# A change to a kernel

A Trainium2 kernel in Tile for eight cores. Each change is traced through the code before it is run; then its result is given, and at the end why.

## The reference

~~~python
import numpy as np
import jax
import jax.numpy as jnp
def _softmax(x, axis=-1):
    return jax.nn.softmax(x, axis=axis)
def _gelu(x):
    return jax.nn.gelu(x, approximate=True)
def _silu(x):
    return jax.nn.silu(x)
def _sigmoid(x):
    return jax.nn.sigmoid(x)
def _layernorm(x, axis=-1, eps=1e-05):
    m = jnp.mean(x, axis=axis, keepdims=True)
    v = jnp.var(x, axis=axis, keepdims=True)
    return (x - m) / jnp.sqrt(v + eps)
def _scatter_add(tgt, idx, src, axis=0):
    return tgt.at[idx].add(src)
def _segment_sum(src, seg, n):
    return jax.ops.segment_sum(src, seg, n)
kernel_name = 'mk_recurrent_d1_jaxref_r8_442af5'
def setup_float32(seed: int=0):
    np.random.seed(seed)
    _w = jnp.asarray
    def _L0_attn_setup():
        import jax, jax.numpy as jnp
        import numpy as np
        B, T, D = (1, 256, 512)
        H, G = (32, 8)
        HD = D // H
        REP = H // G
        KV_DIM = 2 * HD * G
        key = jax.random.key(0)
        k0, k1, k2, k3 = jax.random.split(key, 4)
        x = jax.random.normal(k0, (B, T, D), dtype=jnp.float32)
        Wq = jax.random.normal(k1, (D, D), dtype=jnp.float32) * 0.02
        Wkv = jax.random.normal(k2, (D, KV_DIM), dtype=jnp.float32) * 0.02
        Wo = jax.random.normal(k3, (D, D), dtype=jnp.float32) * 0.02
        bo = jnp.zeros((D,), dtype=jnp.float32)
        return {'x': x, 'Wq': Wq, 'Wkv': Wkv, 'Wo': Wo, 'bo': bo}
    _L0_attn_in = _L0_attn_setup()
    def _L0_ffn_setup():
        import jax, jax.numpy as jnp
        import numpy as np
        D_MODEL = 512
        D_HIDDEN = 1376
        RANK = 16
        BATCH, SEQ = (2, 256)
        def _matmul_lora(x, w, a, b, scale=1.0):
            out = jnp.einsum('bsd,hd->bsh', x, w)
            out = out + jnp.einsum('bsr,hr->bsh', jnp.einsum('bsd,rd->bsr', x, a), b) * scale
            return out
        key = jax.random.key(0)
        ks = jax.random.split(key, 10)
        s = 0.02
        return {'x': jax.random.normal(ks[0], (BATCH, SEQ, D_MODEL), jnp.float32), 'gate_w': jax.random.normal(ks[1], (D_HIDDEN, D_MODEL), jnp.float32) * s, 'up_w': jax.random.normal(ks[2], (D_HIDDEN, D_MODEL), jnp.float32) * s, 'down_w': jax.random.normal(ks[3], (D_MODEL, D_HIDDEN), jnp.float32) * s, 'gate_a': jax.random.normal(ks[4], (RANK, D_MODEL), jnp.float32) * s, 'gate_b': jax.random.normal(ks[5], (D_HIDDEN, RANK), jnp.float32) * s, 'up_a': jax.random.normal(ks[6], (RANK, D_MODEL), jnp.float32) * s, 'up_b': jax.random.normal(ks[7], (D_HIDDEN, RANK), jnp.float32) * s, 'down_a': jax.random.normal(ks[8], (RANK, D_HIDDEN), jnp.float32) * s, 'down_b': jax.random.normal(ks[9], (D_MODEL, RANK), jnp.float32) * s}
    _L0_ffn_in = _L0_ffn_setup()
    _d = {'L0_attn_x': _L0_attn_in['x'], 'L0_attn_Wq': _L0_attn_in['Wq'], 'L0_attn_Wkv': _L0_attn_in['Wkv'], 'L0_attn_Wo': _L0_attn_in['Wo'], 'L0_attn_bo': _L0_attn_in['bo'], 'L0_ffn_gate_w': _L0_ffn_in['gate_w'], 'L0_ffn_up_w': _L0_ffn_in['up_w'], 'L0_ffn_down_w': _L0_ffn_in['down_w'], 'L0_ffn_gate_a': _L0_ffn_in['gate_a'], 'L0_ffn_gate_b': _L0_ffn_in['gate_b'], 'L0_ffn_up_a': _L0_ffn_in['up_a'], 'L0_ffn_up_b': _L0_ffn_in['up_b'], 'L0_ffn_down_a': _L0_ffn_in['down_a'], 'L0_ffn_down_b': _L0_ffn_in['down_b']}
    _x0 = _d['L0_attn_x']
    _d['L0_attn_x'] = jax.random.normal(jax.random.fold_in(jax.random.key(0), 1), (2, 1024, 512), dtype=_x0.dtype)
    del _x0
    return _d
def reference_float32(L0_attn_x, L0_attn_Wq, L0_attn_Wkv, L0_attn_Wo, L0_attn_bo, L0_ffn_gate_w, L0_ffn_up_w, L0_ffn_down_w, L0_ffn_gate_a, L0_ffn_gate_b, L0_ffn_up_a, L0_ffn_up_b, L0_ffn_down_a, L0_ffn_down_b):
    def _L0_attn_ref(x, Wq, Wkv, Wo, bo):
        import jax, jax.numpy as jnp
        import numpy as np
        B, T, D = (1, 256, 512)
        H, G = (32, 8)
        HD = D // H
        REP = H // G
        KV_DIM = 2 * HD * G
        b, t, d = x.shape
        q = jnp.dot(x, Wq).reshape(b, t, H, HD).transpose(0, 2, 1, 3)
        kv = jnp.dot(x, Wkv).reshape(b, t, G, 2, HD).transpose(2, 3, 0, 1, 4)
        k, v = (kv[:, 0], kv[:, 1])
        k = jnp.broadcast_to(k[:, :, None], (G, b, REP, t, HD)).reshape(b, H, t, HD)
        v = jnp.broadcast_to(v[:, :, None], (G, b, REP, t, HD)).reshape(b, H, t, HD)
        scores = jnp.einsum('bhqd,bhkd->bhqk', q, k)
        causal = jnp.triu(jnp.ones((t, t), dtype=bool), 1)
        scores = jnp.where(causal[None, None], -jnp.inf, scores)
        weights = jax.nn.softmax(scores * (1.0 / HD ** 0.5), axis=-1)
        ctx = jnp.einsum('bhqk,bhkd->bhqd', weights, v)
        ctx = ctx.transpose(0, 2, 1, 3).reshape(b, t, d)
        return jnp.dot(ctx, Wo) + bo
    def _L0_ffn_ref(x, gate_w, up_w, down_w, gate_a, gate_b, up_a, up_b, down_a, down_b):
        import jax, jax.numpy as jnp
        import numpy as np
        D_MODEL = 512
        D_HIDDEN = 1376
        RANK = 16
        BATCH, SEQ = (2, 256)
        def _matmul_lora(x, w, a, b, scale=1.0):
            out = jnp.einsum('bsd,hd->bsh', x, w)
            out = out + jnp.einsum('bsr,hr->bsh', jnp.einsum('bsd,rd->bsr', x, a), b) * scale
            return out
        gate = _matmul_lora(x, gate_w, gate_a, gate_b)
        up = _matmul_lora(x, up_w, up_a, up_b)
        hidden = jax.nn.silu(gate) * up
        out = _matmul_lora(hidden, down_w, down_a, down_b)
        return out
    x = L0_attn_x
    xn = _layernorm(x, axis=-1)
    s = _L0_attn_ref(xn, L0_attn_Wq, L0_attn_Wkv, L0_attn_Wo, L0_attn_bo)
    g = _silu(_L0_ffn_ref(xn, L0_ffn_gate_w, L0_ffn_up_w, L0_ffn_down_w, L0_ffn_gate_a, L0_ffn_gate_b, L0_ffn_up_a, L0_ffn_up_b, L0_ffn_down_a, L0_ffn_down_b))
    x = x + s * g
    return x
_drawn_inputs = setup_float32
def setup_float32(seed=0):
    import zlib
    import numpy as np
    out = dict(_drawn_inputs(seed))
    spreads = {'L0_attn_bo': (0.0, 0.8)}
    factors = {'L0_attn_Wq': 8.0,
     'L0_attn_Wkv': 8.0,
     'L0_attn_Wo': 8.0,
     'L0_ffn_gate_w': 8.0,
     'L0_ffn_up_w': 8.0,
     'L0_ffn_down_w': 8.0,
     'L0_ffn_gate_a': 8.0,
     'L0_ffn_gate_b': 8.0,
     'L0_ffn_up_a': 8.0,
     'L0_ffn_up_b': 8.0,
     'L0_ffn_down_a': 8.0,
     'L0_ffn_down_b': 8.0}
    for name, (base, spread) in spreads.items():
        noise = np.random.default_rng([zlib.crc32(name.encode()), seed]).standard_normal(out[name].shape)
        drawn = base * np.exp(spread * noise) if base else spread * noise
        out[name] = jnp.asarray(drawn.astype(out[name].dtype))
    for name, factor in factors.items():
        out[name] = (out[name] * factor).astype(out[name].dtype)
    return out
def setup_inputs():
    return {k: jnp.asarray(v).astype(jnp.bfloat16) for k, v in setup_float32(0).items()}
def reference(**inputs):
    out = reference_float32(**{k: v.astype(jnp.float32) for k, v in inputs.items()})
    return jax.tree.map(lambda v: v.astype(jnp.bfloat16), out)
~~~

## The kernel

This version passes the check below.

~~~python
import concourse.bass as bass
import concourse.tile as tile
from concourse import mybir
BF = mybir.dt.bfloat16
F16 = mybir.dt.float16
F32 = mybir.dt.float32
ALU = mybir.AluOpType
ACTF = mybir.ActivationFunctionType
PSUM = bass.MemoryType.PSUM
D = 512
HID = 1376
SH = HID // 8
RANK = 16
NT = 11
SBW = 2 * 4 * SH + NT * 64
SHIFT = 320.0
EPS = 1e-5
GROUPS = [list(range(8))]
def input_shard_spec():
    return {}
def hw(t):
    return 128 if t < 10 else HID - 1280
def kernel(tc: tile.TileContext, ins: dict, outs: list) -> None:
    nc = tc.nc
    ins = {k: v[:] for k, v in ins.items()}
    x = ins["L0_attn_x"]
    out = outs[0][:]
    pid = nc.partition_id()
    c = pid % 4
    b = pid // 4
    with (
        tc.tile_pool(name="const", bufs=1) as cp,
        tc.tile_pool(name="work", bufs=2) as wp,
        tc.tile_pool(name="pp", bufs=6) as pp,
        tc.tile_pool(name="ps_s", bufs=2, space=PSUM) as ps_s,
        tc.tile_pool(name="ps_a", bufs=2, space=PSUM) as ps_a,
        tc.tile_pool(name="ps_m", bufs=2, space=PSUM) as ps_m,
        tc.manual_schedule(),
    ):
        ve, ac, gp, pe = nc.vector, nc.scalar, nc.gpsimd, nc.tensor
        xown = cp.tile([128, 2, 512], BF, name="xown")
        xv = x.rearrange("b (t i f) d -> b f i t d", t=2, i=128, f=4)
        nc.sync.dma_start(out=xown[:, 0, :], in_=xv[bass.ds(b, 1), bass.ds(c, 1), :, 0, :])
        ac.dma_start(out=xown[:, 1, :], in_=xv[bass.ds(b, 1), bass.ds(c, 1), :, 1, :])
        wkv = cp.tile([128, 4, 256], BF, name="wkv")
        nc.sync.dma_start(out=wkv[:], in_=ins["L0_attn_Wkv"].rearrange("(k p) n -> p k n", p=128))
        wq = cp.tile([128, 4, 512], BF, name="wq")
        ac.dma_start(out=wq[:], in_=ins["L0_attn_Wq"].rearrange("(k p) n -> p k n", p=128))
        gw, ga, gb = {}, {}, {}
        for n in ("gate", "up"):
            gw[n] = cp.tile([86, 2, 512], BF, name=f"{n}w")
            ga[n] = cp.tile([16, 512], BF, name=f"{n}a")
            gb[n] = cp.tile([86, 2, 16], BF, name=f"{n}b")
        dw = cp.tile([64, HID], BF, name="dw")
        da = cp.tile([16, HID], BF, name="da")
        db = cp.tile([64, 16], BF, name="db")
        wo = cp.tile([128, 8, 512], BF, name="wo")
        def fsl(n):
            return ins[n][bass.ds(pid * SH, SH), :].rearrange("(f p) d -> p f d", p=86)
        for n in ("gate", "up"):
            nc.sync.dma_start(out=gb[n][:], in_=fsl(f"L0_ffn_{n}_b"))
            ac.dma_start(out=ga[n][:], in_=ins[f"L0_ffn_{n}_a"])
        nc.sync.dma_start(out=db[:], in_=ins["L0_ffn_down_b"][bass.ds(pid * 64, 64), :])
        for n in ("gate", "up"):
            nc.sync.dma_start(out=gw[n][:], in_=fsl(f"L0_ffn_{n}_w"))
        nc.sync.dma_start(out=dw[:], in_=ins["L0_ffn_down_w"][bass.ds(pid * 64, 64), :])
        nc.sync.dma_start(out=da[:], in_=ins["L0_ffn_down_a"])
        ones_f = cp.tile([128, 128], F32, name="ones_f")
        ident_f = cp.tile([128, 128], F32, name="ident_f")
        id16 = cp.tile([128, 128], F16, name="id16")
        idb = cp.tile([128, 128], BF, name="idb")
        epst = cp.tile([128, 1], F32, name="epst")
        rowi = cp.tile([128, 1], F32, name="rowi")
        mrow = cp.tile([128, 4, 32], F32, name="mrow")
        ve.memset(ones_f[:], 1.0)
        ve.memset(epst[:], EPS)
        gp.affine_select(
            out=ident_f[:], in_=ones_f[:], pattern=[[-1, 128]], compare_op=ALU.is_equal,
            fill=0.0, base=0, channel_multiplier=1,
        )
        for g in range(4):
            gp.iota(
                rowi[32 * g : 32 * g + 32, :], pattern=[[0, 1]], base=0, channel_multiplier=1,
                allow_small_or_imprecise_dtypes=True,
            )
        for g in range(4):
            gp.iota(
                mrow[32 * g : 32 * g + 32, :, :], pattern=[[1, 4], [4, 32]], base=-g, channel_multiplier=-4,
                allow_small_or_imprecise_dtypes=True,
            )
        ve.memset(wo[:], 0.0)
        wkvv = wkv[:].rearrange("p k (h g a e) -> p k h g a e", h=2, g=4, a=2)
        wk2 = cp.tile([128, 4, 4, 2, 16], BF, name="wk2")
        wv2 = cp.tile([128, 4, 2, 4, 16], BF, name="wv2")
        wq2 = cp.tile([128, 4, 2, 4, 4, 2, 16], BF, name="wq2")
        wqv = wq[:].rearrange("p k (g h r e) -> p k h r g e", g=4, h=2, r=4)
        wqz = wq2[:].rearrange("p k h r g z e -> p (k h r g z e)")
        vaug = cp.tile([128, 2, 8, 4, 32], F16, name="vaug")
        vz = vaug[:].rearrange("p b j g e -> p (b j g) e")
        gp.memset(wqz[:, 0:2048], 0.0)
        gp.memset(wqz[:, 2048:4096], 0.0)
        tab = cp.tile([128, 2, 4], F32, name="tab")
        sel = cp.tile([128, 4], F32, name="sel")
        m4 = cp.tile([128, 4, 32], BF, name="m4")
        mask = cp.tile([128, 32], BF, name="mask")
        selv = cp.tile([128, 64], F16, name="selv")
        esel = cp.tile([128, 4, 32], F32, name="esel")
        own, nown, e16, qb = (sel[:, i : i + 1] for i in range(4))
        xnT = cp.tile([128, 4, 256], F16, name="xnT")
        kT = [[cp.tile([128, 4, 128], F16, name=f"kT{h}{q}") for q in range(2)] for h in range(2)]
        qT = [[cp.tile([128, 4, 128], F16, name=f"qT{h}{t}") for t in range(2)] for h in range(2)]
        stats = cp.tile([128, 2, 6], F32, name="stats")
        mv = cp.tile([128, 2, 2], F32, name="mv")
        sd = cp.tile([128, 2], F32, name="sd")
        rs = cp.tile([128, 2], F32, name="rs")
        kb = cp.tile([128, 2], F32, name="kb")
        kvs = cp.tile([128, 2, 8, 32], F16, name="kvs")
        kraw = cp.tile([128, 8, 8, 32], F16, name="kraw")
        vraw = cp.tile([128, 8, 8, 32], F16, name="vraw")
        def place_wq(h):
            for rep in range(4):
                ve.tensor_copy(wq2[:, :, h, rep, :, bass.ds(b, 1), :].squeeze(3), wqv[:, :, h, rep])
        ve.tensor_copy(id16[:], ident_f[:])
        ve.tensor_copy(selv[:], id16[:, bass.ds(b * 64, 64)])
        for t in range(2):
            ve.bn_stats(stats[:, t, :], xown[:, t, :])
            ve.bn_aggr(mv[:, t, :], stats[:, t, :])
            ac.activation(sd[:, t : t + 1], mv[:, t, 1:2], ACTF.Sqrt, bias=epst[:])
        warm = cp.tile([128, 1], F32, name="warm")
        ac.activation(warm[:], sd[:, 1:2], ACTF.Exp, scale=-1.0)
        xns = []
        for t in range(2):
            ve.reciprocal(rs[:, t : t + 1], sd[:, t : t + 1])
            xn = wp.tile([128, 512], F16, name="xn")
            ve.tensor_scalar(
                xn[:], xown[:, t, :], mv[:, t, 0:1], rs[:, t : t + 1], op0=ALU.subtract, op1=ALU.mult
            )
            xns.append(xn)
        for h in range(2):
            ve.tensor_copy(wk2[:, :, :, h, :], wkvv[:, :, h, :, 0, :])
        pts = []
        for t in range(2):
            pt = ps_m.tile([128, 4, 128], F16, name="mt", tag="m")
            for k in range(4):
                pe.transpose(pt[:, k, :], xns[t][:, k * 128 : k * 128 + 128], id16[:])
            pts.append(pt)
        ve.tensor_copy(xnT[:, :, 0:128], pts[0][:])
        ac.copy(xnT[:, :, 128:256], pts[1][:])
        for h in range(2):
            ve.tensor_copy(wv2[:, :, h, :, :], wkvv[:, :, h, :, 1, :])
        place_wq(0)
        kf = kvs[:].rearrange("p a j s -> p a (j s)")
        pk = []
        for a, w in enumerate((wk2, wv2)):
            p_ = ps_m.tile([128, 256], F32, name="mk", tag="m")
            for k in range(4):
                pe.matmul(
                    p_[:], w[:, k].rearrange("p a b e -> p (a b e)"), xnT[:, k, :], start=k == 0, stop=k == 3,
                )
            pk.append(p_)
        ve.tensor_copy(kf[:, 0, :], pk[0][:])
        ac.copy(kf[:, 1, :], pk[1][:])
        with tc.collective(replica_groups=GROUPS, shared_outs=[kraw[:], vraw[:]], sems=2) as cc:
            for a, dst in enumerate((kraw, vraw)):
                inc = cc.remote_dma_broadcast_einops(
                    dst[:], kvs[:, a], remote_sem=cc.sems[a], repeat="R p j s -> S p j R s"
                )
                cc.wait_inc(cc.sems[a], inc, acquire=[dst[:]])
        ve.tensor_scalar(tab[:, 0, 0:1], rowi[:], 16.0, None, op0=ALU.is_lt)
        ve.tensor_scalar(tab[:, 1, 0:1], rowi[:], 16.0, None, op0=ALU.is_ge)
        ve.tensor_scalar(tab[:, 0, 2:3], rowi[:], 16.0, None, op0=ALU.is_equal)
        ve.tensor_scalar(tab[:, 1, 2:3], rowi[:], 0.0, None, op0=ALU.is_equal)
        ve.tensor_scalar(tab[:, :, 1:2], tab[:, :, 0:1], -1.0, None, op0=ALU.mult)
        ve.tensor_scalar(tab[:, :, 3:4], tab[:, :, 2:3], -SHIFT, None, op0=ALU.mult)
        ve.tensor_copy(sel[:].unsqueeze(1), tab[:, bass.ds(b, 1), :])
        def q_mm(h, t):
            pq = ps_m.tile([128, 4, 128], F32, name="mq", tag="m")
            for rep in range(4):
                for k in range(4):
                    pe.matmul(
                        pq[:, rep, :], wq2[:, k, h, rep].rearrange("p g z e -> p (g z e)"),
                        xnT[:, k, 128 * t : 128 * t + 128], start=k == 0, stop=k == 3,
                    )
                if rep == 1:
                    yield
            if t == 0:
                ac.activation(qT[h][t][:], pq[:], ACTF.Identity, bias=qb)
            else:
                ve.tensor_scalar(qT[h][t][:], pq[:], qb, None, op0=ALU.add)
            yield
        def k_recv(h, q):
            if q == 0:
                ve.tensor_scalar(
                    kb[:, h : h + 1], kraw[:, 0, 4 * h, 0:1], nown, e16, op0=ALU.mult, op1=ALU.add
                )
            ve.tensor_scalar(
                kT[h][q][:].rearrange("p j (c s) -> p j c s", c=4),
                kraw[:, 4 * q : 4 * q + 4, 4 * h : 4 * h + 4, :], own, kb[:, h : h + 1], op0=ALU.mult, op1=ALU.add,
            )
        def v_recv(h, q):
            pv = ps_m.tile([128, 4, 64], F32, name="mvv", tag="m")
            for jj in range(4):
                pe.matmul(
                    pv[:, jj, :], vraw[:, 4 * q + jj, 4 * h : 4 * h + 4, :].rearrange("p c s -> p (c s)"),
                    selv[:], start=True, stop=True,
                )
            ve.tensor_copy(vaug[:, h, 4 * q : 4 * q + 4, :, 0:16], pv[:].rearrange("p j (g e) -> p j g e", g=4))
        send = cp.tile([128, SBW], BF, name="send")
        wgu = cp.tile([128, 8, 8, SH], BF, name="wgu")
        wdn = cp.tile([128, 8, NT, 64], BF, name="wdn")
        wguf = wgu[:].rearrange("p a r s -> p a (r s)")
        bT = cp.tile([16, 2 * SH + 64], BF, name="bT")
        def prep_bt():
            pb = ps_m.tile([16, 2 * SH + 64], BF, name="mb", tag="m")
            for a, n in enumerate(("gate", "up")):
                for f in range(2):
                    pe.transpose(
                        pb[:, a * SH + f * 86 : a * SH + f * 86 + 86], gb[n][:, f, :], idb[0:86, 0:86]
                    )
            pe.transpose(pb[:, 2 * SH : 2 * SH + 64], db[:], idb[0:64, 0:64])
            ve.tensor_copy(bT[:], pb[:])
        def prep_gu(a, n, k2):
            pw = ps_m.tile([128, 2, SH], F32, name="mw", tag="m")
            for kk in range(2):
                k = 2 * k2 + kk
                for f in range(2):
                    o = pw[:, kk, f * 86 : f * 86 + 86]
                    pe.matmul(o, gw[n][:, f, k * 128 : k * 128 + 128], idb[0:86, 0:86], start=True, stop=False)
                    pe.matmul(
                        o, ga[n][:, k * 128 : k * 128 + 128],
                        bT[:, a * SH + f * 86 : a * SH + f * 86 + 86], start=False, stop=True,
                    )
            o0 = a * 4 * SH + k2 * 2 * SH
            ve.tensor_copy(send[:, o0 : o0 + 2 * SH], pw[:].rearrange("p k s -> p (k s)"))
        def prep_dn(t0, t1):
            pd = ps_m.tile([128, 8, 64], F32, name="md", tag="m")
            for t in range(t0, t1):
                m = hw(t)
                o = pd[0:m, t - t0, :]
                pe.matmul(o, dw[:, 128 * t : 128 * t + m], idb[0:64, 0:64], start=True, stop=False)
                pe.matmul(o, da[:, 128 * t : 128 * t + m], bT[:, 2 * SH :], start=False, stop=True)
            o0 = 8 * SH + t0 * 64
            nfull = min(t1, 10) - t0
            ve.tensor_scalar(
                send[:, o0 : o0 + 64 * nfull], pd[:, 0:nfull, :].rearrange("p t d -> p (t d)"), 0.5, None, op0=ALU.mult
            )
            if t1 == 11:
                ve.tensor_scalar(
                    send[0:96, SBW - 64 : SBW], pd[0:96, 2, :], 0.5, None, op0=ALU.mult
                )
        def gather_w(which):
            dst = (wgu, wdn)[which]
            with tc.collective(replica_groups=GROUPS, shared_outs=[dst[:]], sems=1) as cc:
                (recv,) = cc.sems
                if which == 0:
                    inc = cc.remote_dma_broadcast_einops(
                        wgu[:], send[:, 0 : 8 * SH].rearrange("p (a s) -> p a s", a=8),
                        remote_sem=recv, repeat="R p a s -> S p a R s",
                    )
                else:
                    inc = cc.remote_dma_broadcast_einops(
                        wdn[:], send[:, 8 * SH :].rearrange("p (t d) -> p t d", d=64),
                        remote_sem=recv, repeat="R p t d -> S p R t d",
                    )
                cc.wait_inc(recv, inc, acquire=[dst[:]])
        hid = cp.tile([128, NT + 1, 256], BF, name="hid")
        g2 = cp.tile([128, 2, 512], F32, name="g2")
        ctxT = [cp.tile([128, 8, 128], BF, name=f"ctx{t}") for t in range(2)]
        def ffn_up():
            prev = None
            def post(t, pg):
                m = hw(t)
                th = wp.tile([128, 256], F32, name="th")
                ac.activation(th[0:m], pg[0:m, 0, :], ACTF.Tanh, scale=0.5)
                sl = wp.tile([128, 256], F32, name="sl")
                ve.scalar_tensor_tensor(sl[0:m], th[0:m], 1.0, pg[0:m, 0, :], op0=ALU.add, op1=ALU.mult)
                ve.tensor_tensor(hid[0:m, t, :], sl[0:m], pg[0:m, 1, :], op=ALU.mult)
            for t in range(NT):
                m = hw(t)
                pg = ps_m.tile([128, 2, 256], F32, name="mg", tag="m")
                for a in range(2):
                    for k in range(4):
                        pe.matmul(
                            pg[0:m, a, :],
                            wguf[:, 4 * a + k, 128 * t : 128 * t + m], xnT[:, k, :], start=k == 0, stop=k == 3,
                        )
                    if a == 0:
                        if prev is not None:
                            post(*prev)
                        yield
                prev = (t, pg)
                yield
            post(*prev)
            yield
        def ffn_down(t):
            pf = ps_m.tile([128, 512], F32, name="mf", tag="m")
            for u in range(NT):
                m = hw(u)
                pe.matmul(
                    pf[:].rearrange("p (r d) -> p r d", r=8),
                    hid[0:m, u, t * 128 : t * 128 + 128],
                    wdn[0:m, :, u, :],
                    start=u == 0, stop=u == NT - 1,
                )
                if u % 3 == 2:
                    yield
            yield
            th = wp.tile([128, 512], F32, name="th2")
            ac.activation(th[:], pf[:], ACTF.Tanh, scale=0.5)
            ve.scalar_tensor_tensor(g2[:, t, :], th[:], 1.0, pf[:], op0=ALU.add, op1=ALU.mult)
            yield
        every = [cp.tile([128, 8, 512], BF, name=f"every{t}") for t in range(2)]
        def finish(t):
            po = ps_m.tile([128, 512], F32, name="mo", tag="m")
            for u in range(8):
                pe.matmul(po[:], ctxT[t][:, u, :], wo[:, u, :], start=u == 0, stop=u == 7)
                if u % 3 == 2:
                    yield
            y = wp.tile([128, 512], F32, name="y")
            ve.scalar_tensor_tensor(y[:], po[:], 0.5, g2[:, t, :], op0=ALU.mult, op1=ALU.mult)
            yo = wp.tile([128, 512], BF, name="yo")
            ve.tensor_tensor(yo[:], y[:], xown[:, t, :], op=ALU.add)
            with tc.collective(replica_groups=GROUPS, shared_outs=[every[t][:]], sems=1) as cc:
                (recv,) = cc.sems
                inc = cc.remote_dma_broadcast_einops(every[t][:], yo[:], remote_sem=recv, repeat="R p f -> S p R f")
                cc.wait_inc(recv, inc, acquire=[every[t][:]])
            for bb in range(2):
                nc.sync.dma_start(
                    out=out[bb].rearrange("(t i c) d -> t i c d", t=2, i=128, c=4)[t],
                    in_=every[t][:, 4 * bb : 4 * bb + 4, :],
                )
            yield
        steps = [(t, h, j) for t in range(2) for h in range(2) for j in range(4 * (t + 1))]
        Os = {}
        def s_exp(s, pr):
            t, h, j = s
            i0 = max(0, 32 * j - 128 * t)
            n = 128 - i0
            S = ps_s.tile([128, 2, 512], F32, name="S")
            P = pp.tile([128, 2, 512], BF, name="P")
            for gi in range(2):
                g = 2 * pr + gi
                pe.matmul(
                    S[:, gi, 0 : 4 * n].rearrange("p (r n) -> p r n", r=4),
                    kT[h][j // 4][32 * g : 32 * g + 32, j % 4, :],
                    qT[h][t][32 * g : 32 * g + 32, :, i0:128],
                    start=True, stop=True,
                )
            ac.activation(P[:, :, 0 : 4 * n], S[:, :, 0 : 4 * n], ACTF.Exp, scale=0.25)
            if 32 * j >= 128 * t:
                dv = P[:, :, 0 : 4 * n].rearrange("p g (r n) -> p g r n", r=4)[:, :, :, 0:32]
                ve.tensor_tensor(
                    dv, dv, mask[:].unsqueeze(1).unsqueeze(1).to_broadcast([128, 2, 4, 32]), op=ALU.mult
                )
            return P
        def pv(s, Ps):
            t, h, j = s
            i0 = max(0, 32 * j - 128 * t)
            n = 128 - i0
            nj = 4 * (t + 1)
            if j == 0:
                Os[t, h] = ps_a.tile([128, 4, 128], F32, name="O")
            O = Os[t, h]
            for g in range(4):
                pe.matmul(
                    O[32 * g : 32 * g + 32, :, i0:128], vaug[:, h, j, g, :],
                    Ps[g // 2][:, g % 2, 0 : 4 * n].rearrange("p (r n) -> p r n", r=4),
                    start=j == 0, stop=j == nj - 1, tile_position=(0, 32 * g),
                )
        def norm(t, h):
            osb = wp.tile([128, 4, 128], F32, name="osb")
            ve.tensor_copy(osb[:], Os[t, h][:])
            lb = ps_m.tile([128, 4, 128], F32, name="lb", tag="m")
            pe.matmul(lb[:], esel[:].rearrange("p g e -> p (g e)"), osb[:], start=True, stop=True)
            R = wp.tile([128, 4, 128], F32, name="R")
            ve.reciprocal(R[:], lb[:])
            ve.tensor_tensor(ctxT[t][:, 4 * h : 4 * h + 4, :], osb[:], R[:], op=ALU.mult)
        def fill0():
            k_recv(1, 0)
            prep_bt()
            yield
            prep_gu(0, "gate", 0)
            yield
            v_recv(0, 0)
            prep_gu(0, "gate", 1)
            yield
            prep_gu(1, "up", 0)
            yield
            prep_gu(1, "up", 1)
            gather_w(0)
            yield
            yield from q_mm(1, 0)
            v_recv(1, 0)
            yield
            prep_dn(0, 8)
            yield
            prep_dn(8, 11)
            gather_w(1)
            yield
            yield from q_mm(0, 1)
            yield from q_mm(1, 1)
            k_recv(0, 1)
            v_recv(0, 1)
            yield
            k_recv(1, 1)
            v_recv(1, 1)
            yield
        def fill1():
            yield from ffn_up()
            yield from ffn_down(0)
            yield from finish(0)
            yield from ffn_down(1)
        def pull(f, n=1):
            for _ in range(n):
                if next(f, "end") == "end":
                    return
        ve.tensor_copy(idb[:], ident_f[:])
        ve.memset(send[96:128, SBW - 64 : SBW], 0.0)
        gp.memset(vz[:, :, 16:32], 0.0)
        gp.memset(vz[:, :, 16:17], 1.0)
        for g in range(4):
            nc.sync.dma_start(
                out=wo[32 * g : 32 * g + 16, :, :],
                in_=ins["L0_attn_Wo"].rearrange("(g u p) d -> g p u d", g=4, u=8, p=16)[g],
            )
        nc.sync.dma_start(out=wo[16:17, 0, :], in_=ins["L0_attn_bo"].unsqueeze(0))
        place_wq(1)
        for _ in q_mm(0, 0):
            pass
        ve.tensor_scalar(m4[:], mrow[:], 0.0, None, op0=ALU.is_ge)
        ve.tensor_copy(mask[:].unsqueeze(1), m4[:, bass.ds(c, 1), :])
        ve.tensor_copy(
            esel[:], ident_f[:].rearrange("p (g e) -> p g e", g=4)[:, :, 16:17].to_broadcast([128, 4, 32])
        )
        k_recv(0, 0)
        f0, f1 = fill0(), fill1()
        old = None
        for i, s in enumerate(steps):
            t = s[0]
            p0 = s_exp(s, 0)
            pull(f0, 2)
            if t == 1 and i >= 12:
                pull(f1, 2)
            p1 = s_exp(s, 1)
            if old is not None:
                pv(*old)
                if old[0][2] == 4 * old[0][0] + 3:
                    norm(*old[0][:2])
            if t == 1 and i >= 12:
                pull(f1)
            old = (s, (p0, p1))
        pv(*old)
        pull(f1, 100)
        norm(1, 1)
        for _ in finish(1):
            pass
~~~

## The check

Each version is built for the chip and then run in the instruction-level simulator with its race detector on. The run must end, and the outputs must be finite and agree with the reference within bounds. A version can fail by a data race, a semaphore race, a deadlock, NaN or inf, wrong values, a read of memory that it has not written, or a refusal by the build. The simulator fills memory that was never written with NaN and refuses most reads of bytes that still belong to an earlier tile. Tile gives a tile its slot at its first write; tiles of one tag take their slots in the order in which the code first writes them, while other ready work may be reordered; a deadlock over slots is found when the kernel is built.

## Change 1, to the kernel above

~~~diff
--- before.py
+++ after.py
@@ -45,30 +45,29 @@
         wkv = cp.tile([128, 4, 256], BF, name="wkv")
         nc.sync.dma_start(out=wkv[:], in_=ins["L0_attn_Wkv"].rearrange("(k p) n -> p k n", p=128))
         wq = cp.tile([128, 4, 512], BF, name="wq")
-        ac.dma_start(out=wq[:], in_=ins["L0_attn_Wq"].rearrange("(k p) n -> p k n", p=128))
-        gw, ga, gb = {}, {}, {}
-        for n in ("gate", "up"):
-            gw[n] = cp.tile([86, 2, 512], BF, name=f"{n}w")
-            ga[n] = cp.tile([16, 512], BF, name=f"{n}a")
-            gb[n] = cp.tile([86, 2, 16], BF, name=f"{n}b")
-        dw = cp.tile([64, HID], BF, name="dw")
-        da = cp.tile([16, HID], BF, name="da")
+        gub = cp.tile([86, 2, 2, 16], BF, name="gub")
+        gua = cp.tile([112, 2, 2, 512], BF, name="gua")
+        dwa = cp.tile([80, HID], BF, name="dwa")
         db = cp.tile([64, 16], BF, name="db")
-        wo = cp.tile([128, 8, 512], BF, name="wo")
+        wo = cp.tile([128, 4, 512], BF, name="wo")
+        bo = cp.tile([1, 512], BF, name="bo")
         def fsl(n):
             return ins[n][bass.ds(pid * SH, SH), :].rearrange("(f p) d -> p f d", p=86)
-        for n in ("gate", "up"):
-            nc.sync.dma_start(out=gb[n][:], in_=fsl(f"L0_ffn_{n}_b"))
-            ac.dma_start(out=ga[n][:], in_=ins[f"L0_ffn_{n}_a"])
+        for a, n in enumerate(("gate", "up")):
+            nc.sync.dma_start(out=gub[:, a, :, :], in_=fsl(f"L0_ffn_{n}_b"))
+            nc.sync.dma_start(out=gua[0:86, a, :, :], in_=fsl(f"L0_ffn_{n}_w"))
+            nc.sync.dma_start(out=gua[96:112, a, :, :], in_=ins[f"L0_ffn_{n}_a"].unsqueeze(1).to_broadcast([16, 2, 512]))
+        nc.sync.dma_start(out=wq[:], in_=ins["L0_attn_Wq"].rearrange("(k p) n -> p k n", p=128))
         nc.sync.dma_start(out=db[:], in_=ins["L0_ffn_down_b"][bass.ds(pid * 64, 64), :])
-        for n in ("gate", "up"):
-            nc.sync.dma_start(out=gw[n][:], in_=fsl(f"L0_ffn_{n}_w"))
-        nc.sync.dma_start(out=dw[:], in_=ins["L0_ffn_down_w"][bass.ds(pid * 64, 64), :])
-        nc.sync.dma_start(out=da[:], in_=ins["L0_ffn_down_a"])
+        nc.sync.dma_start(out=dwa[0:64, :], in_=ins["L0_ffn_down_w"][bass.ds(pid * 64, 64), :])
+        nc.sync.dma_start(out=dwa[64:80, :], in_=ins["L0_ffn_down_a"])
         ones_f = cp.tile([128, 128], F32, name="ones_f")
         ident_f = cp.tile([128, 128], F32, name="ident_f")
         id16 = cp.tile([128, 128], F16, name="id16")
         idb = cp.tile([128, 128], BF, name="idb")
+        rgu = cp.tile([112, 2, 2, 86], BF, name="rgu")
+        rdn = cp.tile([80, 64], BF, name="rdn")
+        onesb = cp.tile([1, 128], BF, name="onesb")
         epst = cp.tile([128, 1], F32, name="epst")
         rowi = cp.tile([128, 1], F32, name="rowi")
         mrow = cp.tile([128, 4, 32], F32, name="mrow")
@@ -88,7 +87,8 @@
                 mrow[32 * g : 32 * g + 32, :, :], pattern=[[1, 4], [4, 32]], base=-g, channel_multiplier=-4,
                 allow_small_or_imprecise_dtypes=True,
             )
-        ve.memset(wo[:], 0.0)
+        ve.memset(gua[64:96, :, :, :], 0.0)
+        ve.memset(rgu[64:96, :, :, :], 0.0)
         wkvv = wkv[:].rearrange("p k (h g a e) -> p k h g a e", h=2, g=4, a=2)
         wk2 = cp.tile([128, 4, 4, 2, 16], BF, name="wk2")
         wv2 = cp.tile([128, 4, 2, 4, 16], BF, name="wv2")
@@ -104,7 +104,6 @@
         m4 = cp.tile([128, 4, 32], BF, name="m4")
         mask = cp.tile([128, 32], BF, name="mask")
         selv = cp.tile([128, 64], F16, name="selv")
-        esel = cp.tile([128, 4, 32], F32, name="esel")
         own, nown, e16, qb = (sel[:, i : i + 1] for i in range(4))
         xnT = cp.tile([128, 4, 256], F16, name="xnT")
         kT = [[cp.tile([128, 4, 128], F16, name=f"kT{h}{q}") for q in range(2)] for h in range(2)]
@@ -120,7 +119,50 @@
         def place_wq(h):
             for rep in range(4):
                 ve.tensor_copy(wq2[:, :, h, rep, :, bass.ds(b, 1), :].squeeze(3), wqv[:, :, h, rep])
+        send = cp.tile([128, SBW], BF, name="send")
+        wgu = cp.tile([128, 8, 8, SH], BF, name="wgu")
+        wdn = cp.tile([128, 8, NT, 64], BF, name="wdn")
+        wguf = wgu[:].rearrange("p a r s -> p a (r s)")
+        def prep_bt():
+            pb = ps_m.tile([128, 4, 86], F32, name="mb", tag="m")
+            for a in range(2):
+                for f in range(2):
+                    pe.matmul(
+                        pb[96:112, 2 * a + f, :], gub[:, a, f, :], idb[0:86, 0:86], start=True, stop=True,
+                        tile_position=(0, 96),
+                    )
+            ac.copy(rgu[96:112].rearrange("p a f s -> p (a f) s"), pb[96:112])
+        def prep_bd():
+            pb = ps_m.tile([128, 64], F32, name="mbd", tag="m")
+            pe.matmul(pb[64:80], db[:], idb[0:64, 0:64], start=True, stop=True, tile_position=(0, 64))
+            ve.tensor_copy(rdn[64:80], pb[64:80])
+        def prep_gu(a, k2):
+            pw = ps_m.tile([128, 2, SH], F32, name="mw", tag="m")
+            for kk in range(2):
+                k = 2 * k2 + kk
+                for f in range(2):
+                    pe.matmul(
+                        pw[:, kk, f * 86 : f * 86 + 86], gua[:, a, f, k * 128 : k * 128 + 128], rgu[:, a, f, :],
+                        start=True, stop=True,
+                    )
+            o0 = a * 4 * SH + k2 * 2 * SH
+            ac.copy(send[:, o0 : o0 + 2 * SH], pw[:].rearrange("p k s -> p (k s)"))
+        def prep_dn(t0, t1):
+            pd = ps_m.tile([128, 8, 64], F32, name="md", tag="m")
+            for t in range(t0, t1):
+                m = hw(t)
+                pe.matmul(pd[0:m, t - t0, :], dwa[:, 128 * t : 128 * t + m], rdn[:], start=True, stop=True)
+            o0 = 8 * SH + t0 * 64
+            nfull = min(t1, 10) - t0
+            ve.tensor_scalar(
+                send[:, o0 : o0 + 64 * nfull], pd[:, 0:nfull, :].rearrange("p t d -> p (t d)"), 0.5, None, op0=ALU.mult
+            )
+            if t1 == 11:
+                ve.tensor_scalar(
+                    send[0:96, SBW - 64 : SBW], pd[0:96, 2, :], 0.5, None, op0=ALU.mult
+                )
         ve.tensor_copy(id16[:], ident_f[:])
+        ve.tensor_copy(idb[:], ident_f[:])
         ve.tensor_copy(selv[:], id16[:, bass.ds(b * 64, 64)])
         for t in range(2):
             ve.bn_stats(stats[:, t, :], xown[:, t, :])
@@ -148,6 +190,10 @@
         ac.copy(xnT[:, :, 128:256], pts[1][:])
         for h in range(2):
             ve.tensor_copy(wv2[:, :, h, :, :], wkvv[:, :, h, :, 1, :])
+        ve.tensor_copy(rgu[0:86].rearrange("p a f s -> p (a f) s"), idb[0:86, 0:86].unsqueeze(1).to_broadcast([86, 4, 86]))
+        ve.tensor_copy(rdn[0:64], idb[0:64, 0:64])
+        prep_bt()
+        prep_gu(0, 0)
         place_wq(0)
         kf = kvs[:].rearrange("p a j s -> p a (j s)")
         pk = []
@@ -205,49 +251,6 @@
                     selv[:], start=True, stop=True,
                 )
             ve.tensor_copy(vaug[:, h, 4 * q : 4 * q + 4, :, 0:16], pv[:].rearrange("p j (g e) -> p j g e", g=4))
-        send = cp.tile([128, SBW], BF, name="send")
-        wgu = cp.tile([128, 8, 8, SH], BF, name="wgu")
-        wdn = cp.tile([128, 8, NT, 64], BF, name="wdn")
-        wguf = wgu[:].rearrange("p a r s -> p a (r s)")
-        bT = cp.tile([16, 2 * SH + 64], BF, name="bT")
-        def prep_bt():
-            pb = ps_m.tile([16, 2 * SH + 64], BF, name="mb", tag="m")
-            for a, n in enumerate(("gate", "up")):
-                for f in range(2):
-                    pe.transpose(
-                        pb[:, a * SH + f * 86 : a * SH + f * 86 + 86], gb[n][:, f, :], idb[0:86, 0:86]
-                    )
-            pe.transpose(pb[:, 2 * SH : 2 * SH + 64], db[:], idb[0:64, 0:64])
-            ve.tensor_copy(bT[:], pb[:])
-        def prep_gu(a, n, k2):
-            pw = ps_m.tile([128, 2, SH], F32, name="mw", tag="m")
-            for kk in range(2):
-                k = 2 * k2 + kk
-                for f in range(2):
-                    o = pw[:, kk, f * 86 : f * 86 + 86]
-                    pe.matmul(o, gw[n][:, f, k * 128 : k * 128 + 128], idb[0:86, 0:86], start=True, stop=False)
-                    pe.matmul(
-                        o, ga[n][:, k * 128 : k * 128 + 128],
-                        bT[:, a * SH + f * 86 : a * SH + f * 86 + 86], start=False, stop=True,
-                    )
-            o0 = a * 4 * SH + k2 * 2 * SH
-            ve.tensor_copy(send[:, o0 : o0 + 2 * SH], pw[:].rearrange("p k s -> p (k s)"))
-        def prep_dn(t0, t1):
-            pd = ps_m.tile([128, 8, 64], F32, name="md", tag="m")
-            for t in range(t0, t1):
-                m = hw(t)
-                o = pd[0:m, t - t0, :]
-                pe.matmul(o, dw[:, 128 * t : 128 * t + m], idb[0:64, 0:64], start=True, stop=False)
-                pe.matmul(o, da[:, 128 * t : 128 * t + m], bT[:, 2 * SH :], start=False, stop=True)
-            o0 = 8 * SH + t0 * 64
-            nfull = min(t1, 10) - t0
-            ve.tensor_scalar(
-                send[:, o0 : o0 + 64 * nfull], pd[:, 0:nfull, :].rearrange("p t d -> p (t d)"), 0.5, None, op0=ALU.mult
-            )
-            if t1 == 11:
-                ve.tensor_scalar(
-                    send[0:96, SBW - 64 : SBW], pd[0:96, 2, :], 0.5, None, op0=ALU.mult
-                )
         def gather_w(which):
             dst = (wgu, wdn)[which]
             with tc.collective(replica_groups=GROUPS, shared_outs=[dst[:]], sems=1) as cc:
@@ -265,7 +268,7 @@
                 cc.wait_inc(recv, inc, acquire=[dst[:]])
         hid = cp.tile([128, NT + 1, 256], BF, name="hid")
         g2 = cp.tile([128, 2, 512], F32, name="g2")
-        ctxT = [cp.tile([128, 8, 128], BF, name=f"ctx{t}") for t in range(2)]
+        ctxT = [cp.tile([128, 4, 128], BF, name=f"ctx{t}") for t in range(2)]
         def ffn_up():
             prev = None
             def post(t, pg):
@@ -312,9 +315,10 @@
         every = [cp.tile([128, 8, 512], BF, name=f"every{t}") for t in range(2)]
         def finish(t):
             po = ps_m.tile([128, 512], F32, name="mo", tag="m")
-            for u in range(8):
-                pe.matmul(po[:], ctxT[t][:, u, :], wo[:, u, :], start=u == 0, stop=u == 7)
-                if u % 3 == 2:
+            pe.matmul(po[:], onesb[:], bo[:], start=True, stop=False)
+            for u in range(4):
+                pe.matmul(po[:], ctxT[t][:, u, :], wo[:, u, :], start=False, stop=u == 3)
+                if u == 1:
                     yield
             y = wp.tile([128, 512], F32, name="y")
             ve.scalar_tensor_tensor(y[:], po[:], 0.5, g2[:, t, :], op0=ALU.mult, op1=ALU.mult)
@@ -347,12 +351,17 @@
                     start=True, stop=True,
                 )
             ac.activation(P[:, :, 0 : 4 * n], S[:, :, 0 : 4 * n], ACTF.Exp, scale=0.25)
+            return P
+        def masks(s, Ps):
+            t, h, j = s
+            i0 = max(0, 32 * j - 128 * t)
+            n = 128 - i0
             if 32 * j >= 128 * t:
-                dv = P[:, :, 0 : 4 * n].rearrange("p g (r n) -> p g r n", r=4)[:, :, :, 0:32]
-                ve.tensor_tensor(
-                    dv, dv, mask[:].unsqueeze(1).unsqueeze(1).to_broadcast([128, 2, 4, 32]), op=ALU.mult
-                )
-            return P
+                for P in Ps:
+                    dv = P[:, :, 0 : 4 * n].rearrange("p g (r n) -> p g r n", r=4)[:, :, :, 0:32]
+                    ve.tensor_tensor(
+                        dv, dv, mask[:].unsqueeze(1).unsqueeze(1).to_broadcast([128, 2, 4, 32]), op=ALU.mult
+                    )
         def pv(s, Ps):
             t, h, j = s
             i0 = max(0, 32 * j - 128 * t)
@@ -368,29 +377,35 @@
                     start=j == 0, stop=j == nj - 1, tile_position=(0, 32 * g),
                 )
         def norm(t, h):
-            osb = wp.tile([128, 4, 128], F32, name="osb")
+            osb = wp.tile([128, 4, 128], BF, name="osb")
             ve.tensor_copy(osb[:], Os[t, h][:])
-            lb = ps_m.tile([128, 4, 128], F32, name="lb", tag="m")
-            pe.matmul(lb[:], esel[:].rearrange("p g e -> p (g e)"), osb[:], start=True, stop=True)
-            R = wp.tile([128, 4, 128], F32, name="R")
-            ve.reciprocal(R[:], lb[:])
-            ve.tensor_tensor(ctxT[t][:, 4 * h : 4 * h + 4, :], osb[:], R[:], op=ALU.mult)
+            pt = ps_m.tile([128, 4, 128], BF, name="pt", tag="m")
+            for r in range(4):
+                pe.transpose(pt[:, r, :], osb[:, r, :], idb[:])
+            R = wp.tile([128, 4, 4], F32, name="R")
+            ptv = pt[:].rearrange("p r (g e) -> p r g e", g=4)
+            ve.reciprocal(R[:], ptv[:, :, :, 16])
+            cq = wp.tile([128, 4, 4, 16], BF, name="cq")
+            ve.tensor_tensor(
+                cq[:].rearrange("p g r e -> p r g e"), ptv[:, :, :, 0:16],
+                R[:].unsqueeze(3).to_broadcast([128, 4, 4, 16]), op=ALU.mult,
+            )
+            yield
+            pc = ps_m.tile([128, 2, 128], BF, name="pc", tag="m")
+            for u in range(2):
+                pe.transpose(pc[:, u, :], cq[:, 2 * u : 2 * u + 2].rearrange("p g r e -> p (g r e)"), idb[:])
+            ve.tensor_copy(ctxT[t][:, 2 * h : 2 * h + 2, :], pc[:])
+            yield
         def fill0():
+            prep_gu(1, 1)
+            gather_w(0)
+            yield
             k_recv(1, 0)
-            prep_bt()
-            yield
-            prep_gu(0, "gate", 0)
-            yield
             v_recv(0, 0)
-            prep_gu(0, "gate", 1)
-            yield
-            prep_gu(1, "up", 0)
-            yield
-            prep_gu(1, "up", 1)
-            gather_w(0)
             yield
             yield from q_mm(1, 0)
             v_recv(1, 0)
+            prep_bd()
             yield
             prep_dn(0, 8)
             yield
@@ -414,43 +429,53 @@
             for _ in range(n):
                 if next(f, "end") == "end":
                     return
-        ve.tensor_copy(idb[:], ident_f[:])
         ve.memset(send[96:128, SBW - 64 : SBW], 0.0)
         gp.memset(vz[:, :, 16:32], 0.0)
         gp.memset(vz[:, :, 16:17], 1.0)
-        for g in range(4):
-            nc.sync.dma_start(
-                out=wo[32 * g : 32 * g + 16, :, :],
-                in_=ins["L0_attn_Wo"].rearrange("(g u p) d -> g p u d", g=4, u=8, p=16)[g],
-            )
-        nc.sync.dma_start(out=wo[16:17, 0, :], in_=ins["L0_attn_bo"].unsqueeze(0))
-        place_wq(1)
+        for gl in range(2):
+            for h in range(2):
+                nc.sync.dma_start(
+                    out=wo[64 * gl : 64 * gl + 64, 2 * h : 2 * h + 2, :],
+                    in_=ins["L0_attn_Wo"].rearrange("(gp gl h p) d -> gl h p gp d", gp=2, gl=2, h=2, p=64)[gl, h],
+                )
+        nc.sync.dma_start(out=bo[:], in_=ins["L0_attn_bo"].unsqueeze(0))
+        ve.memset(onesb[:], 1.0)
+        prep_gu(0, 1)
         for _ in q_mm(0, 0):
             pass
+        prep_gu(1, 0)
         ve.tensor_scalar(m4[:], mrow[:], 0.0, None, op0=ALU.is_ge)
         ve.tensor_copy(mask[:].unsqueeze(1), m4[:, bass.ds(c, 1), :])
-        ve.tensor_copy(
-            esel[:], ident_f[:].rearrange("p (g e) -> p g e", g=4)[:, :, 16:17].to_broadcast([128, 4, 32])
-        )
         k_recv(0, 0)
+        place_wq(1)
         f0, f1 = fill0(), fill1()
+        nf = []
+        def pull(n=1):
+            for _ in range(n):
+                for f in (f0, f1) if step >= 11 else (f0,):
+                    if next(f, "end") != "end":
+                        break
         old = None
-        for i, s in enumerate(steps):
-            t = s[0]
-            p0 = s_exp(s, 0)
-            pull(f0, 2)
-            if t == 1 and i >= 12:
-                pull(f1, 2)
-            p1 = s_exp(s, 1)
+        for step, st in enumerate(steps):
+            p0 = s_exp(st, 0)
+            if nf:
+                if next(nf[0], "end") == "end":
+                    nf.pop()
+            else:
+                pull()
+            if old is not None:
+                masks(*old)
+            p1 = s_exp(st, 1)
             if old is not None:
                 pv(*old)
                 if old[0][2] == 4 * old[0][0] + 3:
-                    norm(*old[0][:2])
-            if t == 1 and i >= 12:
-                pull(f1)
-            old = (s, (p0, p1))
+                    nf.append(norm(*old[0][:2]))
+            pull()
+            old = (st, (p0, p1))
+        masks(*old)
         pv(*old)
-        pull(f1, 100)
-        norm(1, 1)
+        pull(100)
+        for _ in norm(1, 1):
+            pass
         for _ in finish(1):
             pass
~~~

### Trace

1. Hunks in order.
 - Loads: `gw`/`ga`/`gb`/`dw`/`da` become stacked tiles `gub`, `gua` [112,2,2,512] and `dwa` [80,HID]. `wo` shrinks to [128,4,512], `bo` is new, and the Wq load moves to the sync queue.
 - Constants: `rgu`, `rdn` and `onesb` are new. The memset of `wo` becomes memsets of `gua[64:96]` and `rgu[64:96]`. `esel` goes.
 - The prep helpers are rewritten and moved up. `prep_bt` and `prep_gu(0, 0)` run before the kv matmuls, with `idb` made earlier.
 - `ctxT` has 4 blocks, and `finish` gets a one-row bias matmul. `masks` is split from `s_exp`.
 - `norm` becomes a generator with two transposes. `fill0`, `pull` and the main loop are reordered.

2. Load shapes. `gua[0:86, a]` takes `fsl(...)` of shape [86,2,512]. `gua[96:112, a]` takes the rank rows broadcast over f, [16,2,512]; a source that repeats is allowed for a DMA. `dwa` is filled on 0:64 and 64:80, all of its 80 rows. Per partition `gua` is 4096 bytes, against 4096 + 2048 for the old tiles, and `wo` and `ctxT` shrink, so space is no concern.

3. Who writes `gua` before `prep_gu` reads all 112 rows? Rows 86:96 get no DMA, so a memset is needed against NaN: `ve.memset(gua[64:96, :, :, :], 0.0)`. Its range also covers 64:86, which are weight rows. Which access comes first in the code? The DMA `nc.sync.dma_start(out=gua[0:86, a, :, :], in_=fsl(f"L0_ffn_{n}_w"))` stands in the load block, above `ones_f`. The memset stands in the place of the old `ve.memset(wo[:], 0.0)`, below the iota loops.

4. What does that order do? Both touch partitions 64..85, so the dependency is write after write. Tile keeps it in the traced order, and the memset waits for the DMA. No later line writes `gua`. After the memset, rows 64..85 hold zero for both a and both f. The old `wo` memset was harmless there because its DMAs came much later, in the final setup section. Here the DMAs come earlier.

5. Is `rgu` in the same state? `ve.memset(rgu[64:96, :, :, :], 0.0)` comes first. The copy `ve.tensor_copy(rgu[0:86]...` comes later and restores the identity on 64..85, and `prep_bt` fills 96:112. So `rgu` is right, and only `gua` is overwritten after its load.

6. Following `gua` into `prep_gu(0, 0)`: the product is gua[:, 0, f, k-slice].T times rgu. For column s of 0..63 it gives W[s] plus the rank term. For s = 64..85 the identity picks a zero row, so only the rank-16 term is left. For s = 70, f = 1, the hidden unit 86 + 70 = 156 of this core's 172 loses its base weight. That is 22 of 86 columns in each half, 44 of 172 per core, 352 of 1376 in all, for gate and up alike. All eight cores send these columns through `gather_w(0)`, so the loss reaches every token.

7. Size of the error. Weights are drawn with spread 0.02 × 8 = 0.16, and 512 normalized inputs give a base pre-activation of spread about 0.16 × 22.6 = 3.6. The rank term has spread about 3.6 × 0.16 × 4 = 2.3. About a quarter of the hidden units therefore get quite different gates and ups. `hid`, then `pf`, then `g2` change far beyond bf16 rounding, and `y` multiplies the attention by `g2`. The values stay finite.

8. Does anything fail earlier? First the build. The matmul into `pb[96:112, ...]` has `tile_position=(0, 96)`, matching the output's start partition, with K = 86 from partition 0. `pb[64:80]` with (0, 64) agrees likewise. The Trainium skill asks for the column tile to match the output's start, and it does. The copies start at 0, 64 or 96. The PE transposes in `norm` write bf16 from bf16 sources with even unit-step runs. `mb` is 4 × 86 × 4 = 1376 bytes, within one bank, and the PSUM pools still hold 4 + 2 + 2 banks.

9. Does program order supply each read? The segments of `fill0` end at yields 1..13. Step 0 takes 1 and 2, step 1 takes 3 and 4, step 2 takes 5 and 6, step 3 takes 7 and 8.
 - Step 4 reads `kT[1][0]` (segment 2) and `qT[1][0]` (segment 4): done.
 - `pv` of step 0 runs in step 1 and reads `vaug` from segment 2: done.
 - Steps 4 to 7 take 9 and 10, then 11, 12, 13, because `nf` takes the first pull in steps 5 to 7.
 - Step 8 reads `qT[0][1]` (segment 9), step 12 reads `kT[0][1]` (12), step 16 reads `qT[1][1]` (11), step 20 reads `kT[1][1]` (13): all written by then.

10. Could `ps_m` slots deadlock? `norm` takes `pt`, consumes it before its yield, then takes `pc` and consumes it before the next. A suspended `q_mm` or `ffn_up` holds one tile, because `ffn_up` calls `post(*prev)` before its inner yield. So at most two are live when `norm` enters. `pull` moves to `f1` only once `f0` has ended, so the two do not hold tiles at once. With slots taken from a free pool there is no cycle.

11. Is the new `norm` numerically right? Row 32g + e of `osb` becomes column 32g + e of `pt`, and e = 16 is the sum. `cq` is ordered g, r, e, so `pc[:, u]` has row 64·gl + 16r + e with g = 2u + gl. `wo` takes row 256·gp + 128·gl + 64h + p at `wo[64*gl + p, 2*h + gp]`, matching `ctxT` block 2h + u. The bias comes from `onesb` and `bo`, both written before `finish`. `ptv` is the only PSUM tensor input of its multiply.

12. Do the moved masks still come before their readers? `masks(*old)` precedes `pv(*old)` in each trip, and again after the last. Four `P` tiles are live against `bufs=6`, so this stands.

13. Weighing. No refusal, missing write or cycle appears. The zeroing of `gua` rows 64..85 after their load holds on every schedule, because Tile keeps the traced write order. A race there is ruled out by the same tracking. The forecast is a run that ends with finite output that disagrees with the reference.

Verdict before the run: it gives wrong values (chance of passing: 4 in 100).

### Result

The version gave wrong values.

~~~text
AssertionError: relative error 4.597239e-01 > 2e-2
assert 0.45972393213151624 < 0.02
~~~

## Trying a fix

Step 6 found this fault: the relative error 4.597239e-01 against 2e-2 fits 44 of 172 hidden columns per core losing gate and up base weights. `ve.memset(gua[64:96, :, :, :], 0.0)` must precede the DMA into `gua[0:86, a, :, :]`; moving it keeps rows 86:96 zeroed.

~~~diff
--- before.py
+++ after.py
@@ -48,4 +48,5 @@
         gub = cp.tile([86, 2, 2, 16], BF, name="gub")
         gua = cp.tile([112, 2, 2, 512], BF, name="gua")
+        ve.memset(gua[64:96, :, :, :], 0.0)
         dwa = cp.tile([80, HID], BF, name="dwa")
         db = cp.tile([64, 16], BF, name="db")
@@ -88,5 +89,4 @@
                 allow_small_or_imprecise_dtypes=True,
             )
-        ve.memset(gua[64:96, :, :, :], 0.0)
         ve.memset(rgu[64:96, :, :, :], 0.0)
         wkvv = wkv[:].rearrange("p k (h g a e) -> p k h g a e", h=2, g=4, a=2)
~~~

The weight DMAs now follow the memset in traced order, so rows 64..85 end with weights and rows 86..95 with zero; the rank DMA starts at 96 and is untouched. No tile or byte is added, and the new wait runs only from a ready memset to the loads. The remaining risk is a second numerical fault hidden by this one, perhaps in the new `norm` or the bf16 sums, but their index maps agree with `wo`. Chance of passing: 90 in 100.

The patched version passed the check.

The patched version passed, so the moved memset is enough and no second fault shows in this check; it was not run on a chip. The patch cures the fault and keeps the whole change. In exchange, the two loads into `gua[0:86]` now wait for the memset, and so may the loads queued behind them on `nc.sync`. The order replaces the old wait of the memset for those loads. No other place needs mending.

## Why change 1 failed

Tile orders overlapping writes as the code lists them, so whichever write stands last decides the bytes. A filler memset that reaches into loaded rows has to be written before the load. Before the change, `gw` and `ga` were separate tiles with no gap to fill, and `ve.memset(wo[:], 0.0)` stood ahead of the loads of `wo`. `rgu`, which change 1 adds, is safe in change 1 and in the patched version, since its memset precedes its copy. A chip would be harmed too, because the order is the program's own.

The trace in hindsight. The forecast was right. Steps 3 and 4 decided it: they set the load of `gua[0:86]` against the later memset of `gua[64:96]` and found no write after it. Step 6 carried that to 352 hidden units, a count that holds. Step 1 is false where it says `norm` is "a generator with two transposes": the code makes four, `for r in range(4)`, and two more, `for u in range(2)`, so six in two stages. Step 11 describes the layout correctly, so nothing depended on the slip. The pass of the patched version, which only moves the memset, settles the doubts of steps 8 to 12 for this check.

To carry over. When a change pads a stacked tile with a memset that reaches beyond the gap, check that the memset comes before the loads it overlaps; write-order tracking preserves a wrong order as faithfully as a right one.
